# A change to a kernel

A Trainium2 kernel in raw Bass. Each change is traced through the code before it is run; then its result is given, and at the end why.

## The inputs

The reference program's inputs, by name, type and shape:

~~~text
x: float32 [6250, 256]
src: int32 [100000]
dst: int32 [100000]
L0_gnn_W: float32 [512, 256]
L0_gnn_b: float32 [256]
L0_mix_t: float32 [4]
L0_mix_w_qkv: float32 [256, 384]
L0_mix_mem_kv: float32 [2, 4, 32, 4]
L0_mix_w_out: float32 [128, 256]
L0_mix_b_out: float32 [256]
L0_mix_g_out: float32 [256]
L0_mix_g_pre: float32 [256]
L0_ffn_Wr: float32 [256, 8]
L0_ffn_br: float32 [8]
L0_ffn_ln_g: float32 [8, 256]
L0_ffn_ln_b: float32 [8, 256]
L0_ffn_W1: float32 [8, 256, 1024]
L0_ffn_b1: float32 [8, 1024]
L0_ffn_W2: float32 [8, 1024, 256]
L0_ffn_b2: float32 [8, 256]
~~~

## The kernel

This version passes the check below. Parts that the changes do not touch are left out, as marked.

~~~python
from contextlib import ExitStack
import concourse.bass as bass
from concourse import mybir
F32 = mybir.dt.float32
BF16 = mybir.dt.bfloat16
F32R = mybir.dt.float32r
I32 = mybir.dt.int32
U32 = mybir.dt.uint32
ALU = mybir.AluOpType
ACT = mybir.ActivationFunctionType
AX = mybir.AxisListType.X
ds = bass.ds
P = 128
# ... lines 14 to 30 left out
RT = 6
FIRST, SECOND = 3, 4
GROUP_AT = [0, FIRST] + list(range(FIRST + SECOND, NT, RT))
GROUP_LEN = [FIRST, SECOND] + [RT] * (len(GROUP_AT) - 2)
# ... lines 35 to 41 left out
EXPERTS, HIDDEN = 8, 1024
# ... lines 43 to 46 left out
PAYW = 266
W_AT, ID_AT = D, D + EXPERTS
# ... lines 49 to 58 left out
    def after(self, ins):
        self.count = self.count + 1
        ins.then_inc(self.sem, 1)
        self.eng.wait_ge(self.sem, self.count)
# ... lines 63 to 83 left out
def build_program(nc, x, src, dst, gnn_W, gnn_b, w_qkv, mem_kv, w_out, b_out, g_out, g_pre,
                  Wr, br, ln_g, ln_b, W1, b1, W2, b2, out):
    ctx = ExitStack()
    with ctx:
# ... lines 88 to 148 left out
        acc, acc_r = shared("acc", [P, NT + 1, PAYW])
        acc_flat = acc[:, :, :].rearrange("p t w -> p (t w)")
# ... lines 151 to 153 left out
        S, S_r = shared("S", [P, 2, S_GROUP, P])
# ... lines 155 to 174 left out
        before = sb("before", [P, P], BF16)
# ... lines 176 to 184 left out
        cnt = sb("cnt", [P, EXPERTS], BF16)
# ... lines 186 to 238 left out
        eoff = tiny(EXPERTS)
# ... lines 240 to 287 left out
        mv, ixf, posf = tiny3(RT, 2), tiny3(RT, 2), tiny3(RT, 2)
        posi = [tiny3(RT, 2).bitcast(I32) for _ in range(2)]
# ... lines 290 to 292 left out
        oh1, oh2, wv, wt, rk, pp = (small4[:, k * RT * EXPERTS:(k + 1) * RT * EXPERTS].rearrange("p (t e) -> p t e", e=EXPERTS)
                                    for k in range(6))
        picked = sb("picked", [P, RT, EXPERTS], BF16)
        dcnt = sb("dcnt", [P, EXPERTS])
        bank = [ctx.enter_context(nc.psum_tensor(f"bank{i}", [P, 512], F32)) for i in range(8)]
        x_bank, z_bank = bank[0:LN_BUFS], bank[LN_BUFS:2 * LN_BUFS]
        names = """consts_pool consts_dve kv_weights_in kv_weights acc_zeroed weights_in neigh_in dve_links act_links sort_links edges_written edges_in
# ... lines 300 to 309 left out
            lg_mm pick_ready e2_ready rank_mm pay_ready
# ... lines 311 to 360 left out
        def pad_rows(eng, e):
            r = eng.value_load(padpos_i[0:1, e:e + 1], min_val=0, max_val=PADROW - MT)
            eng.dma_start(bucket_d[ds(r, MT), :].rearrange("(j p) w -> p j w", p=P),
                          padrow.rearrange("p (o w) -> p o w", o=1).to_broadcast([P, 2, PAYW])).then_inc(s["pads_out"], 16)
# ... lines 365 to 368 left out
        def _(sp):
            def load_x(n):
                t0, nt = tiles_of(n)
                until(sp, x_in[n % X_AHEAD], 16 * (n // X_AHEAD))
                if n < LN_UNITS - 1:
                    sp.dma_start(x_all[:, t0:t0 + nt, :], x_t[:, t0:t0 + nt, :]).then_inc(x_in[n % X_AHEAD], 16)
# ... lines 375 to 388 left out
                sp.dma_start(edges_d[EFULL + 1:EROWS, k, :], epad[0:1, k * D:k * D + nr * P].rearrange("p (r e) -> p r e", e=P)).then_inc(w, 16)
            for n in range(8, LN_UNITS):
                load_x(n)
            def store_z(n):
                t0, nt = tiles_of(n)
                z_taken(sp, n)
                sp.dma_start(z_t[:, t0:t0 + nt, :], zs[n % LN_BUFS][:, 0:nt, :]).then_inc(z_out[n % LN_BUFS], 16)
            for n in range(8):
                store_z(n)
            sp.wait_ge(s["ecol_ready"], 1)
            sp.dma_start(step_d.rearrange("(p j) -> p j", j=STEPS_J), dcol).then_inc(s["step_rows_out"], 16)
            for n in range(8, 10):
                store_z(n)
            sp.wait_ge(s["step_rows_out"], 16)
            sp.wait_ge(w, 16 * 8)
            sp.dma_start(drow_flat, step_d.rearrange("(o n) -> o n", o=1)).then_inc(s["drow_in"], 16)
            for n in range(10, LN_UNITS):
                store_z(n)
            for t in range(NT):
                sp.wait_ge(s["xa_ready"], t + 1)
                sp.dma_start(xnT_d[t], xTs[:, :]).then_inc(s["xa_out"], 16)
            def load_s(t):
                n = P if t < NT - 1 else TAIL
                sp.dma_start(sB[0:n, :], x[t * P:t * P + n, :]).then_inc(s["sb_in"], 16)
            sp.wait_ge(s["kv_mm"], NT)
            sp.wait_ge(s["xa_out"], 16 * NT)
            sp.dma_start(xTs[:, :], xnT_d[0]).then_inc(s["xb_in"], 16)
            load_s(0)
            def store_b(t):
                sp.wait_ge(s["bu_ready"], t + 1)
                sp.dma_start(bu_d[ds(t, 1), :, 0:D].rearrange("o p d -> (o p) d"), b_s).then_inc(s["bu_out"], 16)
            def io_b(t, first=False, last=False):
                if not last:
                    sp.wait_ge(s["qu_mm"], t + 1)
                    sp.dma_start(xTs[:, :], xnT_d[ds(t + 1, 1)].rearrange("o p d -> (o p) d")).then_inc(s["xb_in"], 16)
                sp.wait_ge(s["qu_evac"], t + 1)
                sp.dma_start(bu_d[ds(t, 1), :, D:2 * D].rearrange("o p d -> (o p) d"), u_s).then_inc(s["u_out"], 16)
                if not first:
                    store_b(t - 1)
                    load_s(t)
            def io_load(t, to, frm):
                io_b(t)
                sp.dma_start(to, frm).then_inc(s["w1_in"], 16)
            def w1_of(e):
                return (w1s[:, ds(e * (DC * HIDDEN), DC * HIDDEN)].rearrange("p (c n) -> p c n", c=DC),
                        W1[ds(e, 1)].rearrange("o (c p) n -> p (o c) n", p=P))
            def store_split(e, q, n):
                sp.wait_ge(s["w2_split"], n + 1)
                for to, frm in ((w2hi_d, w2hi), (w2lo_d, w2lo)):
                    sp.dma_start(to[ds(e, 1), :, q * QW:(q + 1) * QW].rearrange("o p n -> (o p) n"), frm).then_inc(s["w2_out"], 16)
            def io_split(t, q):
                io_b(t)
                n = t - SPLIT_AT
                e = n - q * EXPERTS
                if e > 0:
                    store_split(e - 1, q, n - 1)
                elif q > 0:
                    store_split(EXPERTS - 1, q - 1, n - 1)
                sp.dma_start(w2raw.rearrange("p (c n) -> p c n", n=D),
                             w2_parts[ds(e, 1), q].rearrange("o p c n -> p (o c) n")).then_inc(s["w2raw_in"], 16)
            io_b(0, first=True)
            sp.wait_ge(s["M2_ready"], 1)
            for t in range(1, SPLIT_AT):
                io_load(t, *w1_of(t - 1))
            for t in range(SPLIT_AT, SPLIT_END):
                io_split(t, (t - SPLIT_AT) // EXPERTS)
            io_b(SPLIT_END)
            store_split(EXPERTS - 1, SPLITS - 1, EXPERTS * SPLITS - 1)
            sp.wait_ge(s["w2_out"], 32 * EXPERTS * SPLITS)
            def load_ub(g):
                u, b = (v[:, 0:GROUP_LEN[g], :] for v in ub_of[g])
                t0, nt = GROUP_AT[g], GROUP_LEN[g]
                sp.dma_start(u, bu_t[:, t0:t0 + nt, D:2 * D]).then_inc(pair["u_in"][g % 2], 16)
                sp.dma_start(b, bu_t[:, t0:t0 + nt, 0:D]).then_inc(pair["b_in"][g % 2], 16)
            load_ub(0)
            load_ub(1)
            for t in range(SPLIT_END + 1, NT - 1):
                io_b(t)
            io_b(NT - 1, last=True)
            store_b(NT - 1)
# ... lines 469 to 479 stand in the diff
                            sp.wait_ge(pair["scattered"][k % 2], scattered_by(k))
                    load_ub(g + 2)
            sp.wait_ge(s["padpos_ready"], 1)
            for e in range(0, EXPERTS, 2):
                pad_rows(sp, e)
            sp.wait_ge(s["zrows"], 16 * 3)
            sp.wait_ge(s["pads_out"], 16 * EXPERTS)
            for h in range(2):
                sp.wait_ge(pair["scattered"][h], SCATTERED[h])
            sp.wait_ge(s["moetab_set"], 1)
            def load_xe(t, h, turn):
                r = sp.value_load(moetab[0:1, ds(t, 1)], min_val=0, max_val=PADROW)
                until(sp, s["xe_free"], t - 1)
                sp.dma_start(xe[h], bucket_d[ds(r, MT), :].rearrange("(j p) w -> p j w", p=P)).then_inc(pair["xe_in"][h], 16)
            def load_xes(turn):
                for h in range(2):
                    load_xe(2 * turn + h, h, turn)
            repeat(sp, None, load_xes, 0, MOE_TILES // 2)
            sp.wait_ge(s["y_add"], 16 * 2 * MOE_TILES)
        @block.gpsimd
        def _(pool):
            def iota_f(ap, pattern, base, mult):
                return pool.iota(ap, pattern=pattern, base=base, channel_multiplier=mult, allow_small_or_imprecise_dtypes=True)
            iota_f(iota[:, :], [[1, P]], 0, 0)
            iota_f(pcol, [[0, 1]], 0, 1)
            iota_f(thrL, [[P, NT]], 0, 0)
            iota_f(thrF, [[P, NT]], P, 0)
            iota_f(svals, [[1, STEPS_J]], 0, STEPS_J)
            iota_f(eoff, [[CAP, EXPERTS]], 0, 0)
            iota_f(iota8, [[1, EXPERTS]], 0, 0)
            iota_f(padpos, [[CAP, EXPERTS]], 0, 1)
            iota_f(idcol, [[P, NT]], 0, 1).then_inc(s["consts_pool"], 1)
            def sort_places():
                pool.wait_ge(s["unsorted_ready"], 2)
                with pool.If(pool.value_load(flag[0:1, 0:1], min_val=0, max_val=1) > 0):
                    def place(row):
                        pool.wait_ge(s["row_pos"], row + 1)
                        stand_alone(pool, s["waits_passed"])
                        for k in range(2):
                            pool.indirect_dma_start(out=edges_d.rearrange("r k (e o) -> (r k e) o", o=1),
                                                    out_offset=bass.IndirectOffsetOnAxis(ap=at_i[:, k:k + 1], axis=0),
                                                    in_=edge[:, k:k + 1], in_offset=None).then_inc(s["row_out"], 16)
                    repeat(pool, None, place, 0, EROWS)
                    pool.wait_ge(s["row_out"], 32 * EROWS)
            def step_rows():
                pool.wait_ge(s["ecol_ready"], 1)
                for j in range(STEPS_J):
                    pool.indirect_dma_start(out=steps_e[:, j].rearrange("p k e -> p (k e)"), out_offset=None,
                                            in_=edges_d.rearrange("r k e -> r (k e)"),
                                            in_offset=bass.IndirectOffsetOnAxis(ap=ecol_i[:, j:j + 1], axis=0)
                                            ).then_inc(s["steps_in"], 16)
            sort_places()
            pool.wait_ge(s["edges_written"], 8 * 16)
            step_rows()
            pool.wait_ge(s["tables_ready"], 2)
            z_stored(pool)
            for step in range(STEP_BLOCK * BLOCKS):
                half, k = step // STEP_BLOCK % 2, step % STEP_BLOCK
                if k % S_GROUP == 0:
                    until(pool, s["p_ready"], step - 2 * STEP_BLOCK + S_GROUP)
                    stand_alone(pool, s["waits_passed"])
                pool.indirect_dma_start(out=G_half[half][:, k, 0:D], out_offset=None, in_=z_d[:, :],
                                        in_offset=bass.IndirectOffsetOnAxis(ap=srcT[:, step:step + 1], axis=0)
                                        ).then_inc(g_in[half][k // S_GROUP], 16)
            def scatters(g):
                pool.wait_ge(s["pay_ready"], g + 1)
                stand_alone(pool, s["waits_passed"])
                for tt in range(GROUP_LEN[g]):
                    t = GROUP_AT[g] + tt
                    n = TAIL if t == NT - 1 else P
                    for c in range(2):
                        pool.indirect_dma_start(out=bucket_d[:, :],
                                                out_offset=bass.IndirectOffsetOnAxis(ap=posi[g % 2][0:n, tt, c:c + 1], axis=0),
                                                in_=acc[0:n, t, :], in_offset=None).then_inc(pair["scattered"][g % 2], 16)
            pool.wait_ge(s["late_free"], 1)
            for j in range(2):
                pool.dma_start(bucket_d[PADROW + j * P:PADROW + (j + 1) * P, :], padrow).then_inc(s["zrows"], 16)
            pool.dma_start(out[NT * P:NT * P + P, :], padrow[:, 0:D]).then_inc(s["zrows"], 16)
            pool.wait_ge(s["w2_out"], 32 * EXPERTS * SPLITS)
            w2_after = {1: (2, 3), 2: (7,), 4: (6,), 5: (4, 5), 7: (0, 1)}
# ... lines 560 to 571 left out
            def add_y(t, par, j):
# ... lines 573 to 575 left out
                pool.indirect_dma_start(out=out[:, :], out_offset=bass.IndirectOffsetOnAxis(ap=nid[par][:, j:j + 1], axis=0),
                                        in_=ys[par][:, j, :], in_offset=None, compute_op=ALU.add).then_inc(s["y_add"], 16)
# ... lines 578 to 588 left out
        def _(act):
# ... lines 590 to 602 left out
            def unit_sd(n):
                t0, nt = tiles_of(n)
                act.wait_ge(s["var_ready"], n + 1)
                act.activation(rstd[:, t0:t0 + nt], mean_var[:, t0:t0 + nt, 1], ACT.Sqrt, bias=eps_ln).then_inc(s["ln_sd"], 1)
            def norm_x(to, t):
                return act.activation(to, x_all[:, t, :], ACT.Identity, scale=rstd[:, t:t + 1], bias=mean_var[:, t, 0:1])
            def unit_xn(n):
                t0, nt = tiles_of(n)
                act.wait_ge(s["ln_ready"], n + 1)
                until(act, s["xnT_mm"], n + 1 - LN_BUFS)
                for tt in range(nt):
                    a = norm_x(xn[n % LN_BUFS][:, tt, :], t0 + tt)
# ... lines 615 to 629 left out
            def zero_acc(n):
                w = 2 * PAYW
                return act.activation(acc_flat[:, n * w:(n + 1) * w], zero1.to_broadcast([P, w]), ACT.Copy)
# ... lines 633 to 677 left out
            def late_weights():
                for to, frm in ((w_qu[:, :, HID:HID + D], gnn_W[0:D, :].rearrange("(c p) n -> p c n", p=P)),
                                (w_qu[:, :, 0:HID], w_qkv[:, 0:HID].rearrange("(c p) n -> p c n", p=P)),
                                (bg_bc[:, :], gnn_b.rearrange("(o d) -> o d", o=1).to_broadcast([P, D])),
                                (bo_bc[:, :], b_out.rearrange("(o d) -> o d", o=1).to_broadcast([P, D])),
                                (go_bc[:, :], g_out.rearrange("(o d) -> o d", o=1).to_broadcast([P, D])),
                                (br_bc, br.rearrange("(o d) -> o d", o=1).to_broadcast([P, EXPERTS])),
# ... lines 685 to 765 left out
            def r_relu(g):
                t0, nt = GROUP_AT[g], GROUP_LEN[g]
                for first in range(0, nt, 3):
                    act.wait_ge(s["y_ready"], part(g, first // 3))
                    y = acc[:, t0 + first:t0 + min(first + 3, nt), 0:D]
                    a = act.activation(y, y, ACT.Relu)
                L.after(a)
                for tt in range(nt):
                    a = act.activation(squares[:, tt, :], acc[:, t0 + tt, 0:D], ACT.Square, accum_out=ss6[:, tt:tt + 1])
# ... lines 775 to 780 left out
            def r_pay(g):
                t0, nt = GROUP_AT[g], GROUP_LEN[g]
                act.wait_ge(s["scale_ready"], g + 1)
                act.wait_ge(pair["x1_out"][g % 2], 16 * (g // 2 + 1))
                for tt in range(nt):
                    x1 = acc[:, t0 + tt, 0:D]
# ... lines 787 to 850 left out
        def _(dve):
# ... lines 852 to 863 left out
            dve.memset(cnt[:, :], 0.0)
# ... lines 865 to 874 left out
            for k in range(3):
                a = dve.tensor_scalar(pm[32 * k:32 * k + 32], pcol[32 * k:32 * k + 32], -32.0 * k, None, ALU.add)
            L.after(a)
            def stats(n):
                t0, nt = tiles_of(n)
                dve.wait_ge(x_in[n % X_AHEAD], 16 * (n // X_AHEAD + 1))
                for tt in range(nt):
                    a = dve.bn_stats(bst6[:, 2 * (n % LN_BUFS) + tt, :], x_all[:, t0 + tt, :])
                L.after(a)
                stand_alone(dve, s["waits_passed"])
                for tt in range(nt):
                    a = dve.bn_aggr(mean_var[:, t0 + tt, :], bst6[:, 2 * (n % LN_BUFS) + tt, :])
                a.then_inc(s["var_ready"], 1)
            def scales(n):
                t0, nt = tiles_of(n)
                r = rstd[:, t0:t0 + nt]
                dve.wait_ge(s["ln_sd"], n + 1)
                L.after(dve.reciprocal(r, r))
                mean = mean_var[:, t0:t0 + nt, 0:1]
                dve.scalar_tensor_tensor(out=mean, in0=mean, scalar=-1.0, in1=r.rearrange("p (t o) -> p t o", o=1),
                                         op0=ALU.mult, op1=ALU.mult).then_inc(s["ln_ready"], 1)
# ... lines 896 to 901 left out
            def sort_check():
# ... lines 903 to 912 left out
                L.after(dve.tensor_reduce(bad[0:EP, 0:1], steps_flat[0:EP, 0:n + EJ - 1], AX, ALU.max))
# ... lines 914 to 918 left out
            def sort_edges():
# ... lines 920 to 929 left out
                def count(b):
                    SL.after(dve.tensor_scalar(steps_flat[0:EP, 0:EJ * P], tiles, iota[0:EP, ds(b, 1)], None, ALU.is_equal))
                    SL.after(dve.tensor_reduce(hot[0:EP, ds(b, 1)], steps_flat[0:EP, 0:EJ * P], AX, ALU.add))
# ... lines 933 to 936 left out
                SL.after(dve.tensor_tensor_scan(cum, ones_f[:, 0:BUCKETS], ranks, 0.0, ALU.mult, ALU.add))
                SL.after(dve.tensor_tensor(base, cum, ranks, ALU.subtract))
                def sort_row(row):
# ... lines 940 to 944 left out
                    SL.after(dve.tensor_tensor(ranks, bank[6][:, 0:BUCKETS], base, ALU.add))
                    SL.after(dve.tensor_tensor(ranks, ranks, hot, ALU.mult))
                    dve.tensor_tensor(seen, seen, hot, ALU.add)
                    SL.after(dve.tensor_reduce(pos_f, ranks, AX, ALU.add))
# ... lines 949 to 951 left out
                    SL.after(dve.scalar_tensor_tensor(out=pos_f, in0=row_f, scalar=float(P), in1=pos_f, op0=ALU.mult, op1=ALU.add))
                    dve.tensor_copy(at_i[:, 0:1], pos_f)
                    dve.tensor_scalar(at_i[:, 1:2], pos_f, float(P), None, ALU.add).then_inc(s["row_pos"], 1)
# ... lines 955 to 969 left out
            def step_counts():
# ... lines 971 to 974 left out
                L.after(dve.tensor_tensor_scan(cend, ones49, cr, 0.0, ALU.mult, ALU.add))
                L.after(dve.tensor_tensor(delta[:, 0:NT - 1], Lr[:, 1:NT], Fr[:, 0:NT - 1], ALU.subtract))
                for j in range(STEPS_J):
                    for k, (per_tile, col) in enumerate(((delta, ecol), (ones49, dcol))):
                        at = (2 * j + k) * NT
                        a = dve.scalar_tensor_tensor(out=junk[:, at:at + NT], in0=cend, scalar=svals[:, j:j + 1], in1=per_tile,
                                                     op0=ALU.is_le, op1=ALU.mult, accum_out=col[:, j:j + 1])
                L.after(a)
                L.after(dve.tensor_tensor(ecol, ecol, svals, ALU.add))
                dve.tensor_scalar(ecol_i, ecol, float(EROWS - 1), None, ALU.min)
                dve.tensor_scalar(d128, dcol, float(P), None, ALU.mult).then_inc(s["ecol_ready"], 1)
# ... lines 986 to 1012 left out
            L.after(dve.tensor_tensor(rstd1, mean_var[:, :, 1], rstd, ALU.mult))
            L.after(dve.tensor_tensor(rstd1, rstd1, rstd, ALU.mult))
            dve.tensor_scalar(rstd1, rstd1, float(D), None, ALU.mult).then_inc(s["rstd_ready"], 1)
# ... lines 1016 to 1018 left out
            dve.tensor_scalar(rstd1, rstd, 1.0, None, ALU.add)
            dve.tensor_scalar(r16[:, :], r16[:, :], float(D) ** 0.5, None, ALU.mult).then_inc(s["rstd_ready"], 1)
# ... lines 1021 to 1024 left out
            L.after(dve.tensor_scalar(acc_at, drow_flat, float(PAYW), None, ALU.mult))
            def build_S(group, half, slot):
                dve.tensor_tensor(S_half[half][:, slot, :, :], iota[:, :].rearrange("p (o n) -> p o n", o=1).to_broadcast([P, S_GROUP, P]),
                                  dstT[:, ds(S_GROUP * group, S_GROUP)].rearrange("p (g o) -> p g o", o=1).to_broadcast([P, S_GROUP, P]),
                                  ALU.is_equal).then_inc(s["s_built"], 1)
            def walk(i, half, hooks={}):
# ... lines 1031 to 1033 left out
                for k in range(STEP_BLOCK):
# ... lines 1035 to 1041 left out
                    dve.tensor_tensor(to, to, bank[k % 4][:, 0:ACCW], ALU.add).then_inc(s["acc_done"], 1)
# ... lines 1043 to 1046 left out
            def late_weights():
                dve.wait_ge(s["weights_in"], 16 * (N_WEIGHTS - DC - 1))
                for c in range(DC):
                    a = dve.tensor_scalar(w_qu[:, c, 0:HID], w_qu[:, c, 0:HID], gpre[:, c:c + 1], None, ALU.mult)
                a.then_inc(s["qu_weights"], 1)
            def out_weights():
                dve.tensor_scalar(go_bc[:, :], go_bc[:, :], float(D) ** 0.5, None, ALU.mult)
# ... lines 1054 to 1063 left out
            dve.tensor_copy(acc[:, 0:NT, ID_AT:ID_AT + 1].rearrange("p t o -> p (t o)"), idcol)
# ... lines 1065 to 1080 left out
            dve.tensor_reduce(km1, bank[6][:, 0:P], AX, ALU.max)
            L.after(dve.tensor_reduce(km2, kmem, AX, ALU.max))
            L.after(dve.tensor_tensor(km1, km1, km2, ALU.max))
            dve.tensor_copy(kmaxb, km1.to_broadcast([P, HID])).then_inc(s["km_ready"], 1)
# ... lines 1085 to 1087 left out
            def sub_k(g, nt=8, rows=P):
                until(dve, s["ctx_mm"], g + 0)
                dve.wait_ge(s["kv_act"], NT)
                dve.tensor_tensor(ek[0:rows, 0:nt, :], kv_all[0:rows, ds(8 * g, nt), 0:HID],
                                  kmaxrow[0:rows].rearrange("p (o d) -> p o d", o=1).to_broadcast([rows, nt, HID]),
# ... lines 1093 to 1098 left out
            dve.scalar_tensor_tensor(out=ctxs, in0=bank[5][:, 0:HID], scalar=rS, in1=headmask,
                                     op0=ALU.mult, op1=ALU.mult).then_inc(s["ctx_ready"], 1)
# ... lines 1101 to 1105 left out
            def heads(v):
                return v.rearrange("p (h o) -> p h o", o=1).to_broadcast([P, HEADS, HD])
            def b_q1(t):
                dve.wait_ge(s["qu_mm"], t + 1)
                L.after(dve.tensor_scalar(q_s, bank[4][:, 0:HID], r16[:, ds(t, 1)], None, ALU.mult))
                L.after(dve.tensor_reduce(qm, q4, AX, ALU.max))
                dve.tensor_tensor(q4, q4, heads(qm), ALU.subtract).then_inc(s["q_sub"], 1)
                until(dve, s["u_out"], 16 * t)
                dve.tensor_tensor(u_s, bank[4][:, HID:HID + D], bg_bc[:, :], ALU.add).then_inc(s["qu_evac"], 1)
            def b_q2(t):
                dve.wait_ge(s["q_exp"], t + 1)
                L.after(dve.tensor_reduce(qsum, q4, AX, ALU.add))
                L.after(dve.reciprocal(rq, qsum))
                dve.tensor_tensor(q4, q4, heads(rq), ALU.mult).then_inc(s["q_ready"], 1)
            def b_o1(t):
                dve.wait_ge(s["o_mm"], t + 1)
                dve.tensor_tensor(o_s, bank[6][:, P:P + D], bo_bc[:, :], ALU.add).then_inc(s["o_evac"], 1)
            def b_o2(t):
# ... lines 1124 to 1128 left out
                L.after(dve.scalar_tensor_tensor(out=o_s, in0=o_s, scalar=rnB, in1=go_bc[:, :], op0=ALU.mult, op1=ALU.mult))
                dve.tensor_tensor(b_s, o_s, sB[:, :], ALU.add).then_inc(s["bu_ready"], 1)
# ... lines 1131 to 1137 left out
            def b_fold(e, n):
                dve.wait_ge(s["bf_mm"], 2 * e + n + 1)
                c = bacc[0:EXPERTS, n * 512:(n + 1) * 512]
                dve.scalar_tensor_tensor(out=c, in0=bank[5][0:EXPERTS, :], scalar=ident[0:EXPERTS, ds(e, 1)],
                                         in1=c, op0=ALU.mult, op1=ALU.add).then_inc(s["bf_evac"], 1)
# ... lines 1143 to 1155 left out
                hk[7] = lambda: b_fold(e, 1)
                return hk
            walk(B0, B0 % 2, b_hooks(0, True))
            for first, end, hooks in ((1, SPLIT_AT + 1, b_hooks), (SPLIT_AT + 1, 16, with_split(b_hooks)), (16, 24, with_split(fold_hooks)),
                                      (24, SPLIT_END + 1, with_split(b_hooks)), (SPLIT_END + 1, NT, b_hooks)):
                blocks(lambda i, h, turn: walk(i, h, hooks(i - B0)), B0 + first, B0 + end)
                if end == 24:
                    dve.wait_ge(s["b1_mm"], 1)
                    dve.tensor_copy(b1T[:, :].rearrange("p (e c) -> p c e", c=HC),
                                    bank[5][:, 0:HC * EXPERTS].rearrange("p (c e) -> p c e", e=EXPERTS))
            walk(B0 + NT, (B0 + NT) % 2, {1: lambda: b_o1(NT - 1), 6: lambda: b_o2(NT - 1)})
            blocks(lambda i, h, turn: walk(i, h), B0 + NT + 1, BLOCKS)
            dve.wait_ge(s["acc_done"], STEP_BLOCK * BLOCKS)
            deg = acc[:, 0:NT, D:D + 1].rearrange("p t o -> p (t o)")
            L.after(dve.tensor_scalar(rdeg[:, :], deg, 1.0, None, ALU.max))
            L.after(dve.reciprocal(rdeg[:, :], rdeg[:, :]))
            def r_y(g):
                t0, nt = GROUP_AT[g], GROUP_LEN[g]
                dve.wait_ge(pair["u_in"][g % 2], 16 * (g // 2 + 1))
                for tt in range(nt):
                    y = acc[:, t0 + tt, 0:D]
                    a = dve.scalar_tensor_tensor(out=y, in0=y, scalar=rdeg[:, t0 + tt:t0 + tt + 1], in1=ub_of[g][0][:, tt, :],
                                                 op0=ALU.mult, op1=ALU.add)
                    if tt % 3 == 2 or tt == nt - 1:
                        a.then_inc(s["y_ready"], 1)
            def r_x1(g):
                t0, nt = GROUP_AT[g], GROUP_LEN[g]
                dve.wait_ge(s["nrm_ready"], g + 1)
                dve.wait_ge(pair["b_in"][g % 2], 16 * (g // 2 + 1))
                L.after(dve.tensor_scalar(rn[:, 0:nt], nrm[:, 0:nt], TINY, None, ALU.max))
                L.after(dve.reciprocal(rn[:, 0:nt], rn[:, 0:nt]))
                for tt in range(nt):
                    x1 = acc[:, t0 + tt, 0:D]
                    a = dve.scalar_tensor_tensor(out=x1, in0=x1, scalar=rn[:, tt:tt + 1], in1=ub_of[g][1][:, tt, :],
                                                 op0=ALU.mult, op1=ALU.add)
                a.then_inc(s["x1_ready"], 1)
                dve.wait_ge(s["x1_ready"], g + 1)
                for tt in range(nt):
                    a = dve.bn_stats(st6[:, tt, :], acc[:, t0 + tt, 0:D])
                L.after(a)
                stand_alone(dve, s["waits_passed"])
                for tt in range(nt):
                    a = dve.bn_aggr(mv[:, tt, :], st6[:, tt, :])
                L.after(a)
                dve.tensor_scalar(ve[:, 0:nt, 0:1], mv[:, 0:nt, 1:2], EPS_LN, None, ALU.add)
                dve.tensor_scalar(ve[:, 0:nt, 1:2], mv[:, 0:nt, 1:2], 1.0 + EPS_LN, EPS_LN * EPS_LN, ALU.mult, ALU.add
                                  ).then_inc(s["ve_ready"], 1)
            def r_scale(g):
                nt = GROUP_LEN[g]
                dve.wait_ge(s["sd_done"], g + 1)
                L.after(dve.reciprocal(rsd[:, 0:nt, :], sd[:, 0:nt, :]))
                dve.tensor_tensor(ratio[:, 0:nt].rearrange("p (t o) -> p t o", o=1), sd[:, 0:nt, 1:2], rsd[:, 0:nt, 0:1], ALU.mult)
                dve.scalar_tensor_tensor(out=nbias[:, 0:nt].rearrange("p (t o) -> p t o", o=1), in0=mv[:, 0:nt, 0:1], scalar=-1.0,
                                         in1=rsd[:, 0:nt, 1:2], op0=ALU.mult, op1=ALU.mult).then_inc(s["scale_ready"], 1)
            def r_pick(g):
                nt, tail = GROUP_LEN[g], g == GROUPS - 1
                dve.wait_ge(s["lg_mm"], g + 1)
                L.after(dve.tensor_tensor(lg[:, 0:nt, :], bank[6][:, 0:nt * EXPERTS].rearrange("p (t e) -> p t e", e=EXPERTS),
                                          ratio[:, 0:nt].rearrange("p (t o) -> p t o", o=1).to_broadcast([P, nt, EXPERTS]), ALU.mult))
                L.after(dve.tensor_tensor(lg[:, 0:nt, :], lg[:, 0:nt, :],
                                          br_bc.rearrange("p (o e) -> p o e", o=1).to_broadcast([P, nt, EXPERTS]), ALU.add))
                stand_alone(dve, s["waits_passed"])
                for tt in range(nt):
                    a = dve.max(mx[:, tt, :], lg[:, tt, :])
                L.after(a)
                stand_alone(dve, s["waits_passed"])
                for tt in range(nt):
                    a = dve.max_index(ix[:, tt, :].bitcast(U32), mx[:, tt, :], lg[:, tt, :])
                L.after(a)
                L.after(dve.tensor_copy(ixf[:, 0:nt, :], ix[:, 0:nt, 0:2].bitcast(U32)))
                i8 = iota8.rearrange("p (o e) -> p o e", o=1).to_broadcast([P, nt, EXPERTS])
                dve.tensor_tensor(oh1[:, 0:nt, :], i8, ixf[:, 0:nt, 0:1].to_broadcast([P, nt, EXPERTS]), ALU.is_equal)
                L.after(dve.tensor_tensor(oh2[:, 0:nt, :], i8, ixf[:, 0:nt, 1:2].to_broadcast([P, nt, EXPERTS]), ALU.is_equal))
                if tail:
                    L.after(dve.memset(picked[:, nt - 1, :], 0.0))
                    L.after(dve.tensor_tensor(picked[0:TAIL, nt - 1, :], oh1[0:TAIL, nt - 1, :], oh2[0:TAIL, nt - 1, :], ALU.add))
                n = nt - 1 if tail else nt
                L.after(dve.tensor_tensor(picked[:, 0:n, :], oh1[:, 0:n, :], oh2[:, 0:n, :], ALU.add))
                dve.tensor_tensor(dl[:, 0:nt], mx[:, 0:nt, 1], mx[:, 0:nt, 0], ALU.subtract).then_inc(s["pick_ready"], 1)
            def r_place(g):
# ... lines 1236 to 1251 stand in the diff
                L.after(dve.tensor_tensor(w2[:, 0:nt], e2[:, 0:nt], w1[:, 0:nt], ALU.mult))
                def per_row(v):
# ... lines 1254 to 1260 stand in the diff
            dve.memset(picked[:, :, :], 0.0)
            L.after(dve.memset(padrow, 0.0))
            dve.tensor_scalar(padrow[:, ID_AT:ID_AT + 1], pcol, float(NT * P), None, ALU.add).then_inc(s["late_free"], 1)
            r_x1(0)
            r_scale(0)
            for g in range(1, GROUPS):
                r_x1(g)
                if g + 1 < GROUPS:
                    r_y(g + 1)
                r_pick(g - 1)
                r_scale(g)
                r_place(g - 1)
            r_pick(GROUPS - 1)
            r_place(GROUPS - 1)
            cf, ntf, ce = (rk[:, k, :] for k in range(3))
            ci, dl8, j8 = pp[:, 0, :].bitcast(I32), pp[:, 1, :], pp[:, 2, :]
            rc, ec = ss6[:, 0:1], ss6[:, 1:2]
            dve.wait_ge(s["mtab_cnt"], 1)
            L.after(dve.tensor_copy(cf, bank[5][:, 64:64 + EXPERTS]))
            dve.tensor_tensor(padpos_i, padpos, cf, ALU.add).then_inc(s["padpos_ready"], 1)
            L.after(dve.tensor_scalar(ci, cf, float(MT - 1), None, ALU.add))
            L.after(dve.tensor_scalar(ci, ci, 8, None, ALU.logical_shift_right))
            L.after(dve.tensor_copy(ntf, ci))
            L.after(dve.tensor_tensor_scan(ce, ones49[:, 0:EXPERTS], ntf, 0.0, ALU.mult, ALU.add))
            L.after(dve.tensor_scalar(dl8, ntf, -float(MT), float(CAP), ALU.mult, ALU.add))
            L.after(dve.scalar_tensor_tensor(out=j8, in0=ce, scalar=pcol, in1=dl8, op0=ALU.is_le, op1=ALU.mult, accum_out=rc))
            L.after(dve.scalar_tensor_tensor(out=j8, in0=ce, scalar=pcol, in1=ones49[:, 0:EXPERTS], op0=ALU.is_le, op1=ALU.mult, accum_out=ec))
            L.after(dve.scalar_tensor_tensor(out=rc, in0=pcol, scalar=float(MT), in1=rc, op0=ALU.mult, op1=ALU.add))
            dve.tensor_scalar(tile_table[:, 0:1], rc, float(PADROW), None, ALU.min)
            dve.tensor_scalar(tile_table[:, 1:2], ec, float(EXPERTS - 1), None, ALU.min).then_inc(s["mtab_ready"], 1)
            dve.wait_ge(s["mtab_mm"], 1)
            dve.wait_ge(pair["scattered"][0], scattered_by(0))
            dve.tensor_copy(moetab[0:1, :], bank[6][0:1, 0:2 * P]).then_inc(s["moetab_set"], 1)
            for g in (1, 2):
                dve.wait_ge(pair["scattered"][g % 2], scattered_by(g))
            L.after(dve.memset(sel[:, :, :], 0.0))
            for e in range(EXPERTS):
                a = dve.tensor_scalar(sel[0:96, e, :], pm[0:96].to_broadcast([96, P]), float(e), None, ALU.is_equal)
            a.then_inc(s["sel_ready"], 1)
            dve.wait_ge(s["moetab_set"], 1)
            dve.wait_ge(s["fold_done"], 2 * EXPERTS)
            for g in (W1_FREE - 1, W1_FREE):
                dve.wait_ge(pair["scattered"][g % 2], scattered_by(g))
            def first_weights(t, q, e):
                dve.wait_ge(s["w1hi_ready"], MOE_PARTS * t + q + 1)
                cols = slice(q * PART, (q + 1) * PART)
                dve.tensor_tensor(w1lo[:, :, cols].bitcast(F32R), w1_part(e, q), w1hi[:, :, cols], ALU.subtract).then_inc(s["w1_ready"], 1)
            def turned(t, par, e):
                dve.wait_ge(s["xT2_mm"], t + 1)
                until(dve, s["h_mm"], MOE_PARTS * (t - 1))
                L.after(dve.tensor_copy(xhi[par].bitcast(F32R), bank[4][:, :]))
                dve.tensor_copy(b1c[par], b1T[:, ds(e * HC, HC)])
                dve.tensor_tensor(xlo[par].bitcast(F32R), bank[4][:, :], xhi[par], ALU.subtract).then_inc(s["xs_ready"], 1)
            def take_rows(t, par, e):
                dve.tensor_copy(wid[par][:, :, 0:1], xe[par][:, :, ds(W_AT + e, 1)])
                dve.tensor_copy(wid[par][:, :, 1:2], xe[par][:, :, ID_AT:ID_AT + 1]).then_inc(s["xe_free"], 1)
            def weigh(t, par):
                dve.wait_ge(s["l2_done"], MOE_PARTS * (t + 1))
                dve.wait_ge(s["xe_free"], t + 1)
                until(dve, s["y_add"], 32 * (t - 1))
                dve.tensor_copy(nid[par].rearrange("p (j o) -> p j o", o=1), wid[par][:, :, 1:2])
                for j in range(2):
                    a = dve.tensor_scalar(ys[par][:, j, :], bank[6 + par][:, j * D:(j + 1) * D], wid[par][:, j, 0:1], None, ALU.mult)
                a.then_inc(s["ys_ready"], 1)
            def moe(i, par):
                if in_range(i, 1):
                    e_rows = expert_of(dve, i + 1)
                if in_range(i, -1):
                    weigh(i - 1, 1 - par)
                if in_range(i, 1):
                    if in_range(i, -1):
                        dve.wait_ge(s["ys_ready"], i)
                    take_rows(i + 1, 1 - par, e_rows)
                if in_range(i, 2):
                    e = expert_of(dve, i + 2)
                for q in range(MOE_PARTS):
                    if in_range(i, 2):
                        first_weights(i + 2, q, e)
                    if in_range(i, 1):
                        dve.wait_ge(s["h_hi"], MOE_PARTS * (i + 1) + q + 1)
# ... lines 1341 to 1351 left out
        def _(pe):
# ... lines 1353 to 1515 left out
            def r_turn(g):
                t0, nt = GROUP_AT[g], GROUP_LEN[g]
                for half in range((nt + 2) // 3):
                    pe.wait_ge(s["pay_x"], part(g, half))
                    for tt in range(3 * half, min(3 * half + 3, nt)):
                        at = (tt - 3 * half) % 2 * D
                        for c in range(DC):
                            m = pe.transpose(bank[2 * half + (tt - 3 * half) // 2][:, at + c * P:at + (c + 1) * P],
                                             acc[:, t0 + tt, c * P:(c + 1) * P], ident[:, :])
# ... lines 1525 to 1536 left out
            def r_rank(g):
                pe.wait_ge(s["pick_ready"], g + 1)
                for tt in range(GROUP_LEN[g]):
                    to = bank[5][:, tt * EXPERTS:(tt + 1) * EXPERTS]
                    pe.matmul(to, before[:, :], picked[:, tt, :], start=True, stop=False)
                    for b in range(tt):
                        pe.matmul(to, ones_b[:, :], picked[:, b, :], start=False, stop=False)
                    m = pe.matmul(to, ones_b[:, :], cnt[:, :], start=False, stop=True)
                m.then_inc(s["rank_mm"], 1)
# ... lines 1546 to 1552 left out
            pe.wait_ge(s["pay_ready"], GROUPS)
            pe.matmul(bank[5][:, 64:64 + EXPERTS], ones_b[:, :], cnt[:, :], start=True, stop=True).then_inc(s["mtab_cnt"], 1)
# ... lines 1555 to 1558 left out
            for _ in range(WARM):
                pe.matmul(bank[7][:, :], before[:, :], ones_b[:, :].rearrange("p (o n) -> p o n", o=1).to_broadcast([P, 4, P]),
# ... lines 1561 to 1586 left out
            def layer2(t, par, q, e):
                n = MOE_PARTS * t + q
                to = [bank[6 + par][:, j * D:(j + 1) * D] for j in range(2)]
                if q == 0:
                    until(pe, s["ys_ready"], t - 1)
                    pe.matmul(bank[6 + par][:, :], sel[:, ds(e, 1), :].rearrange("p o n -> p (o n)"),
                              brows[:, :].rearrange("p (o d) -> p o d", o=1).to_broadcast([P, 2, D]), start=True, stop=False,
# ... lines 1594 to 1654 left out
~~~

## The check

Each version is built for the chip and then run in the instruction-level simulator with its race detector on. The run must end, and the outputs must be finite and agree with the reference within bounds. A version can fail by a data race, a semaphore race, a deadlock, NaN or inf, wrong values, a read of memory that it has not written, or a refusal by the build. The simulator fills memory that was never written with NaN and refuses most reads of bytes that still belong to an earlier tile.

## Change 1, to the kernel above

~~~diff
--- before.py
+++ after.py
@@ -469,11 +469,12 @@
             sp.wait_ge(s["u_out"], 16 * NT)
             sp.wait_ge(s["bu_out"], 16 * NT)
             load_ub(2)
-            load_ub(3)
             for g in range(GROUPS):
                 t0, nt = GROUP_AT[g], GROUP_LEN[g]
                 sp.wait_ge(s["x1_ready"], g + 1)
                 sp.dma_start(out_t[:, t0:t0 + nt, :], acc[:, t0:t0 + nt, 0:D]).then_inc(pair["x1_out"][g % 2], 16)
+                if g == 0:
+                    load_ub(3)
                 if 2 <= g <= GROUPS - 3:
                     if ub_of[g + 2] is ub_acc:
                         for k in (1, 2):
@@ -1236,16 +1237,6 @@
                 t0, nt = GROUP_AT[g], GROUP_LEN[g]
                 if g >= 2:
                     dve.wait_ge(pair["scattered"][g % 2], scattered_by(g - 2))
-                dve.tensor_reduce(dcnt[:, :], picked[:, 0:nt, :].rearrange("p t e -> p e t"), AX, ALU.add)
-                dve.wait_ge(s["rank_mm"], g + 1)
-                L.after(dve.tensor_tensor(rk[:, 0:nt, :], bank[5][:, 0:nt * EXPERTS].rearrange("p (t e) -> p t e", e=EXPERTS),
-                                          eoff.rearrange("p (o e) -> p o e", o=1).to_broadcast([P, nt, EXPERTS]), ALU.add))
-                dve.tensor_tensor(wv[:, 0:nt, :], rk[:, 0:nt, :], oh1[:, 0:nt, :], ALU.mult)
-                L.after(dve.tensor_tensor(pp[:, 0:nt, :], rk[:, 0:nt, :], oh2[:, 0:nt, :], ALU.mult))
-                dve.tensor_reduce(posf[:, 0:nt, 0], wv[:, 0:nt, :], AX, ALU.add)
-                L.after(dve.tensor_reduce(posf[:, 0:nt, 1], pp[:, 0:nt, :], AX, ALU.add))
-                dve.tensor_copy(posi[g % 2][:, 0:nt, :], posf[:, 0:nt, :])
-                dve.tensor_tensor(cnt[:, :], cnt[:, :], dcnt[:, :], ALU.add)
                 dve.wait_ge(s["e2_ready"], g + 1)
                 L.after(dve.tensor_scalar(w1[:, 0:nt], e2[:, 0:nt], 1.0, None, ALU.add))
                 L.after(dve.reciprocal(w1[:, 0:nt], w1[:, 0:nt]))
@@ -1254,7 +1245,17 @@
                     return v[:, 0:nt].rearrange("p (t o) -> p t o", o=1).to_broadcast([P, nt, EXPERTS])
                 dve.tensor_tensor(wv[:, 0:nt, :], oh1[:, 0:nt, :], per_row(w1), ALU.mult)
                 L.after(dve.tensor_tensor(wt[:, 0:nt, :], oh2[:, 0:nt, :], per_row(w2), ALU.mult))
-                dve.tensor_tensor(acc[:, t0:t0 + nt, W_AT:W_AT + EXPERTS], wv[:, 0:nt, :], wt[:, 0:nt, :], ALU.add).then_inc(s["pay_ready"], 1)
+                dve.tensor_tensor(acc[:, t0:t0 + nt, W_AT:W_AT + EXPERTS], wv[:, 0:nt, :], wt[:, 0:nt, :], ALU.add)
+                L.after(dve.tensor_reduce(dcnt[:, :], picked[:, 0:nt, :].rearrange("p t e -> p e t"), AX, ALU.add))
+                dve.wait_ge(s["rank_mm"], g + 1)
+                L.after(dve.tensor_tensor(rk[:, 0:nt, :], bank[5][:, 0:nt * EXPERTS].rearrange("p (t e) -> p t e", e=EXPERTS),
+                                          eoff.rearrange("p (o e) -> p o e", o=1).to_broadcast([P, nt, EXPERTS]), ALU.add))
+                dve.tensor_tensor(wv[:, 0:nt, :], rk[:, 0:nt, :], oh1[:, 0:nt, :], ALU.mult)
+                L.after(dve.tensor_tensor(pp[:, 0:nt, :], rk[:, 0:nt, :], oh2[:, 0:nt, :], ALU.mult))
+                dve.tensor_reduce(posf[:, 0:nt, 0], wv[:, 0:nt, :], AX, ALU.add)
+                L.after(dve.tensor_reduce(posf[:, 0:nt, 1], pp[:, 0:nt, :], AX, ALU.add))
+                dve.tensor_copy(posi[g % 2][:, 0:nt, :], posf[:, 0:nt, :]).then_inc(s["pay_ready"], 1)
+                L.after(dve.tensor_tensor(cnt[:, :], cnt[:, :], dcnt[:, :], ALU.add))
                 dve.wait_ge(s["pay_ready"], g + 1)
             r_y(0)
             r_y(1)
~~~

### Trace

1. The diff, hunk by hunk.
- Hunk 1 (SP): `load_ub(3)` moves from before the group loop to after the `x1_out` store of g = 0. It touches `ub_of[3]`, `bu_t`, `u_in[1]`, `b_in[1]`, `x1_ready`.
- Hunk 2 (DVE, `r_place`): the ranking block (`dcnt`, `rank_mm` wait, `rk`, `wv`, `pp`, `posf`, `posi`, `cnt`, `bank[5]`) leaves the top.
- Hunk 3 (DVE): the block returns after the write of `acc[..., W_AT:W_AT + EXPERTS]`. The `dcnt` reduce gains `L.after`, `pay_ready` moves to the `posi` copy, and the `cnt` add follows it under `L.after`.

2. Can the moved load block? SP now waits `x1_ready >= 1` before `load_ub(3)`. DVE order: `r_y(0)`, `r_y(1)`, `r_x1(0)`, `r_scale(0)`; g = 1: `r_x1(1)`, `r_y(2)`; g = 2: `r_x1(2)`, `r_y(3)`. `r_x1(0)` needs `b_in[0] >= 16` from `load_ub(0)`. `r_y(3)` needs `u_in[1] >= 32`, long after `x1_ready` reaches 1. No cycle forms.

3. Semaphore values on `u_in[1]`: load 1 gives 16, load 3 gives 32. `r_y(1)` waits for 16 and precedes `r_x1(0)`, so load 3 now issues after that wait has passed. `b_in[1] >= 16` is waited in `r_x1(1)`, which is not ordered with load 3 in either version; load 3 only comes later now. Whether SP waits for load 1 first, and what `ub_of[3]` aliases, lies partly in lines left out. Here the later issue puts load 3 behind one more wait, and its readers `r_y(3)` and `r_x1(3)` still wait on `u_in[1]` and `b_in[1]`.

4. Inside `r_place`. `wv` is written by `oh1 * per_row(w1)`, read by the `acc` add, then rewritten by `rk * oh1`. Between them stand `L.after` on the `dcnt` reduce and `L.after` on the `rk` add, so the rewrite waits. `pp` under `L.after` precedes the `posf` reduces; the second reduce under `L.after` precedes the `posi` copy. `dcnt` is complete before the `cnt` add. The `scattered` wait still heads the function and guards `posi[g % 2]`. `bank[5]` is read only after `rank_mm >= g + 1`, and that wait also puts the `cnt` write after the rank matmuls that read `cnt`.

5. Is `e2_ready` dependent on the moved block? It is now waited before `rank_mm`. Its producer is left out; `pick_ready` precedes both waits, and the ranking block held no increment other than `L` links, so nothing visible closes a cycle.

6. What does `pay_ready` cover now? Earlier DVE instructions: the `acc` weights write and the `posi` copy, both read by `scatters(g)` after `pool.wait_ge(s["pay_ready"], g + 1)`. The `acc` write is several `L.after` links earlier. The scatters are covered. The `cnt` add is issued after the instruction that carries the increment, so `pay_ready` no longer covers it. Before the change the add stood ahead of that instruction.

7. Readers of `cnt`, first `r_rank(g)`: `pe.wait_ge(s["pick_ready"], g + 1)` then `pe.matmul(to, ones_b[:, :], cnt[:, :], ...)`. For g = 1, `r_pick(1)` runs in trip g = 2, after `r_place(0)` of trip g = 1, whose `L.after` on the `cnt` add completes it. The same holds for a middle group. `r_pick(GROUPS - 1)` follows `r_place(GROUPS - 2)`. These reads are ordered.

8. The last reader: `pe.wait_ge(s["pay_ready"], GROUPS)` then `pe.matmul(bank[5][:, 64:64 + EXPERTS], ones_b[:, :], cnt[:, :], start=True, stop=True)`. In `r_place(GROUPS - 1)` the `posi` copy raises `pay_ready` to GROUPS, and the next DVE instruction writes `cnt[:, :]`. PE is released by the copy and reads `cnt` with no wait on the add; `L.after` makes only DVE wait on its own semaphore. The next DVE step towards PE is a wait, `dve.wait_ge(s["mtab_cnt"], 1)`, after the add, so it does not put the read before the write either. Lines 1546 to 1552 are left out; the printed wait directly before the matmul is the one on `pay_ready`. The Trainium skill, "Trainium Architecture — The Big Picture", states that engines run in parallel and synchronize only through semaphores. The SBUF write of `cnt` and this matmul's read are unordered on every schedule.

9. The bank side of that matmul: its `start=True` write to `bank[5]` follows the DVE read into `rk`, which precedes the `posi` copy through `L.after`. No bank conflict arises there.

10. Weighing. The moved load and the reordering within `r_place` close on their waits. The unordered `cnt` write and read at the last group exists on every schedule. A stale count would give wrong `padpos_i` and `tile_table`, but that comes after the matmul, so the race detector should report the access first. The forecast is a data race on `cnt`.

Verdict before the run: it fails with a data race (chance of passing: 6 in 100).

### Result

The version failed with a data race.

~~~text
RaceCondition: Single-core race (core 0)
READ(cnt) without proper synchronization with prior op WRITE(cnt) which is DVE instruction #2595, but this READ is only synchronized with DVE instructions through #2594.
Prior Instruction I-17811 : DVE TensorTensor out=[dt.bfloat16@cnt_set:[[8, 128], [1, 8]]] in=[dt.bfloat16@cnt_set:[[8, 128], [1, 8]], dt.float32@dcnt_set:[[8, 128], [1, 8]]] op=AluOpType.add  update:S[dve_links]++1
Current Instruction I-22724 :  PE Matmult wait:S[pay_ready]>=9 out=[dt.float32@bank5_set+64:[[512, 128], [1, 8]]] in=[dt.bfloat16@cnt_set:[[8, 128], [1, 8]], dt.bfloat16@ones_b_set:[[128, 128], [1, 128]]] start_tensor_calc=True stop_tensor_calc=True tile_size=(128, 128) tile_position=(0, 0)  update:S[mtab_cnt]++1
~~~

## Trying a fix

Step 8 found this fault. DVE #2595 is the `cnt` add I-17811; the `posi` copy carrying `pay_ready` is #2594, so PE's I-22724, waiting `pay_ready` >= 9, misses the add. Putting the add ahead of the copy makes that increment cover both.

~~~diff
--- before.py
+++ after.py
@@ -1255,6 +1255,6 @@
                 dve.tensor_reduce(posf[:, 0:nt, 0], wv[:, 0:nt, :], AX, ALU.add)
                 L.after(dve.tensor_reduce(posf[:, 0:nt, 1], pp[:, 0:nt, :], AX, ALU.add))
+                dve.tensor_tensor(cnt[:, :], cnt[:, :], dcnt[:, :], ALU.add)
                 dve.tensor_copy(posi[g % 2][:, 0:nt, :], posf[:, 0:nt, :]).then_inc(s["pay_ready"], 1)
-                L.after(dve.tensor_tensor(cnt[:, :], cnt[:, :], dcnt[:, :], ALU.add))
                 dve.wait_ge(s["pay_ready"], g + 1)
             r_y(0)
~~~

The add now precedes the copy that raises `pay_ready`, so both the last `cnt` matmul and the scatters are covered. The add still follows the `rank_mm` wait and the completed `dcnt` reduce. The closing DVE wait on `pay_ready` orders the next group. One `L` link per group goes, with its wait. The remaining risk is a fault hidden in left-out lines, perhaps around the moved `load_ub(3)` or the producer of `e2_ready`; it weighs little. Chance of passing: 92 in 100.

The patched version passed the check.

The run confirms the cure: the add precedes the copy that raises `pay_ready`, though the patched version was not run on a chip. No link stands between the two, so coverage of the add rests on DVE finishing in order, which the check accepts. The patch gives up only the add's place behind the increment. The moved `load_ub(3)` passed with the rest, not alone, and the run shows no further fault.

## Why change 1 failed

A semaphore wait covers a write only if that write comes no later than the increment that the wait counts; the message applies this rule. Before the change, `pay_ready` stood on the `acc` weights add, behind the `cnt` add with several `L.after` links between. A chip is exposed as well: the matmul could read `cnt` without the last group's `dcnt`, giving wrong `padpos_i` and `tile_table` (not run).

The trace in hindsight. Step 8 decided it, built on step 6. Steps 3 and 5 rested partly on left-out lines (what `ub_of[3]` aliases, the producer of `e2_ready`), and step 8 noted unseen PE lines before the wait. Step 3 also left open whether SP waits for load 1; the SP lines from `load_ub(1)` to the moved load are printed and hold no wait on `u_in[1]` or `b_in[1]`. The patched version keeps the moved `load_ub(3)` and the earlier `e2_ready` wait, and it passed, so the check raises nothing against either; that is a simulator result.

To carry over. When a change moves a `then_inc` or reorders instructions around it, list every waiter on that semaphore and every buffer read or written behind each wait. For each compute access that must come before such a use (two PE matmuls apart), check that the incrementing instruction makes it, or is a later compute instruction or a later drain of the same engine, or that another wait or an explicit drain orders the two. Look above all at the last loop trip, where no later increment may cover it.
